# A change to a kernel

A Trainium2 kernel in raw Bass. Each change is traced through the code before it is run; then its result is given, and at the end why.

## The inputs

The reference program's inputs, by name, type and shape:

~~~text
L0_attn_x: float32 [16, 256, 128]
L0_attn_w_q: float32 [128, 1024]
L0_attn_w_k: float32 [128, 1024]
L0_attn_w_v: float32 [128, 2048]
L0_attn_w_a: float32 [128, 16]
L0_attn_w_b: float32 [128, 16]
L0_attn_w_g: float32 [128, 2048]
L0_attn_w_out: float32 [2048, 128]
L0_attn_A_log: float32 [16]
L0_attn_dt_bias: float32 [16]
L0_attn_conv_q: float32 [1024, 4]
L0_attn_conv_k: float32 [1024, 4]
L0_attn_conv_v: float32 [2048, 4]
L0_attn_norm_w: float32 [128]
L0_ffn_gate_w: float32 [8, 128]
L0_ffn_wg: float32 [8, 128, 176]
L0_ffn_wu: float32 [8, 128, 176]
L0_ffn_wd: float32 [8, 176, 128]
L0_ffn_swg: float32 [128, 352]
L0_ffn_swu: float32 [128, 352]
L0_ffn_swd: float32 [352, 128]
~~~

## The kernel

This version passes the check below. Parts that the changes do not touch are left out, as marked.

~~~python
from contextlib import ExitStack
import concourse.bass as bass
from concourse import mybir
F32 = mybir.dt.float32
I32 = mybir.dt.int32
ALU = mybir.AluOpType
ACT = mybir.ActivationFunctionType
AX_X = mybir.AxisListType.X
P = 128
HEADS = 16
DK = 64
DV = 128
TAPS = 4
TILES = 2
TOK = TILES * P
PAD = TAPS - 1
BLOCKS = 2 * HEADS * DK // P
QBLOCKS = BLOCKS // 2
GROUPS = 8
SUPERS = 4
# ... lines 21 to 23 left out
LEVELS = (16, 32)
EXPERTS = 8
INTER = 176
UNIT = 2 * INTER
CHUNKS = EXPERTS // 2 + 1
# ... lines 29 to 34 left out
C_ID, C_LE, C_GT, C_YM = 0, 128, 256, 384
C_IND = C_YM + 64 * len(LEVELS)
C_SUB = C_IND + 4 * HEADS - 2
C_END = C_SUB + SUB * SUB
def build_layer(nc, x, w_q, w_k, w_v, w_a, w_b, w_g, w_out, A_log, dt_bias, conv_q, conv_k, conv_v,
                norm_w, gate_w, wg, wu, wd, swg, swu, swd, consts, out):
    batches = x.shape[0]
    with ExitStack() as ctx:
# ... lines 43 to 47 left out
        w_val = sb("w_val", [P, HEADS * DV])
        w_gate = sb("w_gate", [P, HEADS * DV])
# ... lines 50 to 53 left out
        w_down = sb("w_down", [P, CHUNKS, 3, P])
# ... lines 55 to 61 left out
        ident = con[:, C_ID:C_ID + P]
        le_mask = con[:, C_LE:C_LE + P]
        gt_mask = con[:, C_GT:C_GT + P]
        xin = sb("xin", [P, TILES, P])
        xn = sb("xn", [P, TILES, P])
        xT = sb("xT", [P, TOK])
        qkT = sb("qkT", [P, BLOCKS, TOK])
        eb = sb("eb", [P, GROUPS, 4, P])
# ... lines 70 to 76 left out
        ktok = sb("ktok", [P, HEADS, DK])
# ... lines 78 to 81 left out
        x2 = sb("x2", [P, TILES, P])
        xn2 = sb("xn2", [P, TILES, P])
        sgate = sb("sgate", [P, TILES, HEADS, DV])
# ... lines 85 to 91 left out
        vT = flat_y.rearrange("p (j t) -> p j t", t=TOK)
        flat_ymid = ymid[:, :, :, :].rearrange("p s i t -> p (s i t)")
        gm = [flat_ymid[:, 512 * i:512 * (i + 1)].rearrange("p (h t) -> p h t", h=4) for i in range(2)]
        bm = [flat_ymid[:, 1024 + 512 * i:1024 + 512 * (i + 1)].rearrange("p (h t) -> p h t", h=4) for i in range(2)]
        oT = eb
        zf = [zbuf[:, i, :] for i in range(2)]
        zT = [zTbuf[:, i, :] for i in range(2)]
        hT = hTbuf[:, :]
# ... lines 100 to 115 left out
        def by_group(t, g):
            c, q, par = g // 4, (g % 4) // 2, g % 2
            v = t[:, c]
            v = v[:, 8 * q:8 * q + 8]
            if len(v.shape) == 3:
                return v.rearrange("p (k two) d -> p two k d", two=2)[:, par]
            return v.rearrange("p (k two) -> p two k", two=2)[:, par]
        def over_cols(v, n):
            return v.unsqueeze(2).broadcast_to([P, v.shape[1], n])
        def over_heads(v, n):
# ... lines 126 to 169 stand in the diff
            order += [("oT", g) for g in range(4, 8)] + [("attn", 1)]
            return order
        def assign(order):
# ... lines 173 to 178 stand in the diff
                n += 1
                fill_at[key] = (b, turns[b])
                turns[b] += 1
# ... lines 182 to 191 stand in the diff
        def bank(*key):
            return banks[fill_at[key][0]]
        def full(*key):
            return bank_filled[fill_at[key][0]]
        def await_fill(eng, *key):
            b, t = fill_at[key]
            eng.wait_ge(bank_filled[b], t + 1)
# ... lines 199 to 209 left out
        gm_ready = sem("gm_ready")
# ... lines 211 to 219 left out
        p_ready = sem("p_ready")
        kscale_ready = sem("kscale_ready")
# ... lines 222 to 226 left out
        v_tap3 = sem("v_tap3")
# ... lines 228 to 242 left out
        sgate_ready = sem("sgate_ready")
# ... lines 244 to 247 left out
        route_args = sem("route_args")
        route_exps = sem("route_exps")
        w_exp_ready = sem("w_exp_ready")
        sg_ready = sem("sg_ready")
        sgw_ready = sem("sgw_ready")
        z_ready = sem("z_ready")
        zT_ready = sem("zT_ready")
        out_ready = sem("out_ready")
# ... lines 256 to 260 left out
        zT_used = sem("zT_used")
# ... lines 262 to 275 left out
        read_by = {
# ... lines 277 to 279 left out
            "qk_": lambda g: (p_ready, g + 1), "ktok": lambda q: (ktok_ready, q + 1),
            "Y": lambda n, s: (y_masked, SUPERS * level(n) + s + 1),
            "TY": lambda n, s: (t_ready, SUPERS * level(n) + s + 1),
            "WY": lambda n, s: (w_ready, SUPERS * level(n) + s + 1),
            "Y64": lambda s: (y64_ready, s + 1), "W64": lambda s: (full_ready, s + 1),
# ... lines 285 to 293 stand in the diff
                what, *at = before[key]
                pe.wait_ge(*read_by[what](*at))
        def sm(i, n=32):
            return small[:, i, 0:TILES * n].rearrange("p (c n) -> p c n", c=TILES)
        ab_arg, ab_exp, abt1, abt2, abt3, abt4 = (sm(i) for i in range(6))
        g_tok, beta_tok, m_tok, b_tok = (sm(6 + i, HEADS) for i in range(4))
# ... lines 300 to 308 left out
        with nc.Block() as block:
            @block.sync
            def _(sp):
# ... lines 312 to 334 left out
            def _(act):
# ... lines 336 to 345 left out
            def _(dve):
# ... lines 347 to 353 left out
        def turn_of(b_in, b_out):
            attention, experts = b_in is not None, b_out is not None
            order = fill_order(attention, experts)
# ... lines 357 to 361 left out
            def tiles_of_seq(t, b):
                at = slice(b, b + 1) if isinstance(b, int) else bass.ds(b, 1)
                return t[at, :, :].rearrange("o (c p) d -> p (o c) d", p=P)
            with nc.Block() as block:
                @block.sync
                def _(sp):
                    if attention:
                        sp.dma_start(xin[:, :, :], tiles_of_seq(x, b_in)).then_inc(x_loaded, 16)
                        sp.wait_ge(nt_ready, GROUPS)
# ... lines 371 to 388 left out
                    if experts:
                        sp.wait_ge(out_ready, TILES)
                        sp.dma_start(tiles_of_seq(out, b_out), xn2[:, :, :]).then_inc(out_stored, 16)
                        sp.wait_ge(out_stored, 16)
                @block.tensor
                def _(pe):
                    T = nc.tensor
                    def mm(o, l, r, start=True, stop=True):
                        return T.matmul(o, l, r, start=start, stop=stop)
                    def experts_input():
# ... lines 399 to 402 left out
                        last.then_inc(full("hT", 0), 1)
                        claim(pe, "route", 0)
                        pe.wait_ge(hT_ready, 1)
                        for c in range(TILES):
                            last = mm(bank("route", 0)[:, EXPERTS * c:EXPERTS * (c + 1)], hT[:, c * P:(c + 1) * P], w_route[:, :])
                        last.then_inc(full("route", 0), 1)
# ... lines 409 to 449 stand in the diff
                    for c in range(TILES):
                        last = T.transpose(bank("xT", 0)[:, c * P:(c + 1) * P], xn[:, c, :], ident)
                    last.then_inc(full("xT", 0), 1)
                    claim(pe, "ab", 0)
                    pe.wait_ge(xT_ready, 1)
                    for c in range(TILES):
                        last = mm(bank("ab", 0)[:, 32 * c:32 * (c + 1)], xT[:, c * P:(c + 1) * P], w_ab[:, :])
                    last.then_inc(full("ab", 0), 1)
                    def project(what, i, w):
                        claim(pe, what, i)
                        for j in range(2):
                            last = mm(bank(what, i)[:, TOK * j:TOK * (j + 1)], w[:, (2 * i + j) * P:(2 * i + j + 1) * P], xT[:, :])
# ... lines 462 to 479 stand in the diff
                    for j in range(BLOCKS):
                        pe.wait_ge(sq_ready, j // 2 + 1)
                        at = C_IND + 2 * HEADS - 2 - 2 * j
                        last = mm(bank("norms", 0)[0:2 * HEADS, 0:TOK], con[:, at:at + 2 * HEADS], sq[:, j, :],
                                  start=(j == 0), stop=(j == BLOCKS - 1))
                    last.then_inc(full("norms", 0), 1)
                    claim(pe, "normsT", 0)
                    pe.wait_ge(norm_copied, 1)
                    for c in range(TILES):
# ... lines 489 to 494 stand in the diff
                    for g in range(GROUPS):
                        claim(pe, "kk", g)
                        pe.wait_ge(qk_ready, BLOCKS // 2)
                        for k, h in enumerate(heads_of(g)):
# ... lines 499 to 509 stand in the diff
                            last = mm(bank("qk_", g)[:, k * P:(k + 1) * P], head_T(h, g // 4, QBLOCKS), head_T(h, g // 4, 0))
                        last.then_inc(full("qk_", g), 1)
                    def fill_ktok(q):
                        claim(pe, "ktok", q)
                        for j in range(4):
                            last = T.transpose(bank("ktok", q)[:, j * P:(j + 1) * P], qkT[:, QBLOCKS + 4 * q + j, 0:P], ident)
                        last.then_inc(full("ktok", q), 1)
                    def fill_vt(i):
# ... lines 518 to 522 left out
                        last.then_inc(full("vt", i), 1)
                    def fill_Y(n, s):
# ... lines 525 to 527 left out
                        else:
                            pe.wait_ge(t_ready, SUPERS * (level(n) - 1) + s + 1)
# ... lines 530 to 534 left out
                        last.then_inc(full("Y", n, s), 1)
                    def fill_TY(n, s):
                        claim(pe, "TY", n, s)
                        pe.wait_ge(y_masked, SUPERS * level(n) + s + 1)
                        if level(n):
                            pe.wait_ge(w_ready, SUPERS * (level(n) - 1) + s + 1)
# ... lines 541 to 544 left out
                        last.then_inc(full("TY", n, s), 1)
                    def fill_WY(n, s):
# ... lines 547 to 551 left out
                        last.then_inc(full("WY", n, s), 1)
                    hi, lo_ = slice(HALF, P), slice(0, HALF)
                    done = SUPERS * (len(LEVELS) - 1)
                    def fill_Y64(s):
# ... lines 556 to 559 left out
                        last.then_inc(full("Y64", s), 1)
                    def fill_W64(s):
                        claim(pe, "W64", s)
                        pe.wait_ge(y64_ready, s + 1)
                        pe.wait_ge(w_ready, done + s + 1)
# ... lines 565 to 574 stand in the diff
                        pe.wait_ge(full_ready, g // 2 + 1)
                        if c == 0:
                            pe.wait_ge(r_ready, max(vt_order.index(2 * q), vt_order.index(2 * q + 1)) + 1)
                        else:
# ... lines 579 to 581 left out
                        last.then_inc(full("y", g), 1)
                    def attend(g):
                        claim(pe, "o", g)
                        pe.wait_ge(p_ready, g + 1)
# ... lines 586 to 588 left out
                        last.then_inc(full("o", g), 1)
                    def read_state(what, g, block0):
# ... lines 591 to 595 left out
                        last.then_inc(full(what, g), 1)
                    for g in range(4):
                        solve(g)
                    for q in range(2):
# ... lines 600 to 602 left out
                        for h in range(8 * q, 8 * q + 8):
                            po, j = DK * (h % 2), (h % 8) // 2
                            last = mm(bank("state", q)[po:po + DK, j * DV:(j + 1) * DV], ktok[:, h, :], ysol[:, 0, h, :])
                        last.then_inc(full("state", q), 1)
# ... lines 607 to 613 stand in the diff
                        attend(g)
                        read_state("qs", g, 0)
                    for c in range(TILES):
                        for g in range(4 * c, 4 * c + 4):
# ... lines 618 to 621 left out
                            last.then_inc(full("oT", g), 1)
# ... lines 623 to 628 left out
                        last.then_inc(full("attn", c), 1)
                @block.scalar
                def _(act):
                    A = nc.scalar
                    def copy_hT():
                        await_fill(act, "hT", 0)
                        A.activation(hT, bank("hT", 0)[:, 0:TOK], ACT.Copy).then_inc(hT_ready, 1)
# ... lines 636 to 662 stand in the diff
                    act.wait_ge(ab_args, 1)
                    A.activation(ab_exp, ab_arg, ACT.Exp, scale=-1.0).then_inc(ab_exps, 1)
                    def newest_tap(what, i, dst, first_block, done):
                        await_fill(act, what, i)
                        for j in range(2):
                            last = A.activation(dst[:, 2 * i + j, :], bank(what, i)[:, TOK * j:TOK * (j + 1)], ACT.Copy,
                                                scale=taps[:, first_block + 2 * i + j, TAPS - 1:TAPS])
                        last.then_inc(done, 1)
                    for i in range(BLOCKS // 2):
                        newest_tap("qk", i, qkT, 0, tap3_done)
                    for i in range(GROUPS):
# ... lines 674 to 708 stand in the diff
                                silu_v(silus)
                                silus += 1
                            await_fill(act, "vt", *at)
                            A.activation(vr[:, c, 4 * n:4 * n + 4, :].rearrange("p h d -> p (h d)"), bank("vt", *at)[:, :],
                                         ACT.Copy).then_inc(v_ready, 1)
                        elif what == "Y64":
                            s, = at
                            await_fill(act, "Y64", s)
                            A.activation(ymid[HALF:P, s, :, :].rearrange("p i t -> p (i t)"), bank("Y64", s)[HALF:P, :],
                                         ACT.Copy).then_inc(y64_ready, 1)
                        elif what == "W64":
                            s, = at
                            await_fill(act, "W64", s)
                            A.activation(nt[0:HALF, 2 * s:2 * s + 2, :, HALF:P].rearrange("p a k t -> p (a k) t"),
                                         bank("W64", s)[0:HALF, :].rearrange("p (i t) -> p i t", i=8),
                                         ACT.Copy).then_inc(full_ready, 1)
                    def copy_y(g):
                        await_fill(act, "y", g)
                        A.activation(by_group(ysol, g), bank("y", g)[:, :].rearrange("p (k d) -> p k d", k=4),
                                     ACT.Copy).then_inc(y_ready, 1)
                    def copy_o(g):
                        await_fill(act, "o", g)
                        A.activation(by_group(vr, g), bank("o", g)[:, :].rearrange("p (k d) -> p k d", k=4),
                                     ACT.Copy).then_inc(o_copied, 1)
# ... lines 733 to 740 left out
                    for q in range(2):
                        await_fill(act, "state", q)
                        A.activation(state[:, 4 * q:4 * q + 4, :].rearrange("p j d -> p (j d)"), bank("state", q)[:, :],
                                     ACT.Copy).then_inc(state_ready, 1)
# ... lines 745 to 753 left out
                    def copy_oT(g):
                        await_fill(act, "oT", g)
# ... lines 756 to 763 left out
                def _(dve):
                    V = nc.vector
                    steps = [0]
# ... lines 767 to 777 left out
                    def layernorm(src, dst, done):
# ... lines 779 to 781 left out
                        dve.wait_ge(dve_step, steps[0])
# ... lines 783 to 785 left out
                        dve.wait_ge(dve_step, steps[0])
# ... lines 787 to 797 left out
                    def route_logits():
                        await_fill(dve, "route", 0)
                        logits = bank("route", 0)[:, 0:TILES * EXPERTS].rearrange("p (c e) -> p c e", c=TILES)
                        row_max(rtmax, logits)
                        V.tensor_tensor(rt[0], logits, over_cols(rtmax, EXPERTS), ALU.subtract).then_inc(route_args, 1)
                    def route_weights():
# ... lines 804 to 816 left out
                        link(V.tensor_tensor(rt[3], rt[3], rt[5], ALU.add))
                        link(V.tensor_tensor(rt[3], rt[3], rt[2], ALU.mult))
                        row_sum(rtsum, rt[3])
                        link(V.tensor_scalar(rtsum, rtsum, 1e-20, None, ALU.add))
# ... lines 821 to 833 stand in the diff
                        route_weights()
                        for u in range(len(units)):
                            expert_unit(u)
                        expert_outputs()
# ... lines 838 to 842 left out
                    await_fill(dve, "ab", 0)
# ... lines 844 to 849 left out
                    def conv(what, i, dst, first_block, tap3, step, done):
                        await_fill(dve, what, i)
# ... lines 852 to 867 left out
                    def conv_v(i):
                        conv("v", i, vT, BLOCKS, v_tap3, v_conv_step, v_conv_done)
# ... lines 870 to 888 left out
                    V.tensor_tensor(g_tok, t3, over_heads(decay_row[:, :], TILES), ALU.mult).then_inc(g_ready, 1)
                    for i in range(2, BLOCKS // 2):
                        conv_qk(i)
                    await_fill(dve, "normsT", 0)
                    V.tensor_scalar(z_qk, bank("normsT", 0)[:, 0:64].rearrange("p (c n) -> p c n", c=TILES), L2_EPS, None,
                                    ALU.add).then_inc(norms_read, 1)
# ... lines 895 to 905 left out
                    for g in range(GROUPS):
                        dve.wait_ge(decay_ready, g + 1)
                        dve.wait_ge(bm_ready, g + 1)
                        V.tensor_tensor(eb[:, g], eb[:, g], bm[g % 2], ALU.mult).then_inc(B_ready, 1)
                        await_fill(dve, "kk", g)
                        dve.wait_ge(B_ready, g + 1)
                        V.scalar_tensor_tensor(out=nt[:, g], in0=bank("kk", g)[:, :].rearrange("p (k t) -> p k t", k=4),
                                               scalar=-1.0, in1=eb[:, g], op0=ALU.mult, op1=ALU.mult).then_inc(nt_ready, 1)
                    for g in range(4):
                        q, par = g // 2, g % 2
                        ks = kscale[:, 8 * q:8 * q + 8].rearrange("p (k two) -> p two k", two=2)[:, par]
                        V.tensor_copy(ks, eb[:, g, :, P - 1]).then_inc(kscale_ready, 1)
                    if experts:
                        route_weights()
                    conv_v(0)
                    link(V.tensor_copy(sub_w, con[:, C_SUB:C_END].rearrange("p (a b) -> p a b", a=SUB).unsqueeze(1)
# ... lines 922 to 928 stand in the diff
                                             sub_n[:, :, 0:i, i].unsqueeze(2).broadcast_to([P, 2, i, i]), ALU.mult))
# ... lines 930 to 955 stand in the diff
                            await_fill(dve, "ktok", q)
                            V.tensor_tensor(ktok[:, 8 * q:8 * q + 8, :], bank("ktok", q)[:, :].rearrange("p (h d) -> p h d", h=8),
                                            over_cols(kscale[:, 8 * q:8 * q + 8], DK), ALU.mult).then_inc(ktok_ready, 1)
                        elif what == "Y":
                            n, s = at
                            mask = con[:, C_YM + HALF * level(n):C_YM + HALF * (level(n) + 1)]
                            await_fill(dve, "Y", n, s)
                            V.tensor_tensor(ymid[:, s], as_halves(bank("Y", n, s)[:, :]), over_heads(mask, 8),
                                            ALU.mult).then_inc(y_masked, 1)
                        elif what == "TY":
                            n, s = at
                            await_fill(dve, "TY", n, s)
                            V.tensor_tensor(tinv[:, s], as_halves(bank("TY", n, s)[:, :]), tinv[:, s], ALU.add)\
                                .then_inc(t_ready, 1)
                        elif what == "WY":
                            n, s = at
                            await_fill(dve, "WY", n, s)
                            if n < LEVELS[-1]:
                                V.tensor_tensor(winv[:, s], as_halves(bank("WY", n, s)[:, :]), winv[:, s], ALU.add)\
                                    .then_inc(w_ready, 1)
                            else:
                                for lo in (0, HALF):
                                    r = slice(lo, lo + HALF)
                                    last = V.tensor_tensor(
                                        nt[r, 2 * s:2 * s + 2, :, lo:lo + HALF].rearrange("p a k t -> p (a k) t"),
                                        as_halves(bank("WY", n, s)[r, :]), winv[r, s], ALU.add)
                                last.then_inc(w_ready, 1)
                    for g in range(4, 8):
                        await_fill(dve, "ks", g)
                        dve.wait_ge(r_ready, GROUPS)
                        for k, h in enumerate(heads_of(g)):
                            last = V.scalar_tensor_tensor(out=vr[:, 1, h, :], in0=bank("ks", g)[:, k * P:(k + 1) * P],
# ... lines 988 to 993 stand in the diff
                        z, f = o_z[:, c, :], o_fac[:, c, :]
                        link(V.tensor_tensor(z, a, a, ALU.mult))
                        link(V.tensor_tensor(z, z, o_ssq[:, c, :], ALU.mult))
                        link(V.tensor_scalar(z, z, 1.0 / DV, RMS_EPS, ALU.mult, ALU.add))
                        rsqrt(f, z, nw2[:, 0:HEADS])
                        link(V.tensor_tensor(f, f, a, ALU.mult))
                    def gate(g):
                        c, q = g // 4, (g % 4) // 2
                        dve.wait_ge(sgate_ready, 4 * c + 2 * q + 2)
# ... lines 1003 to 1009 left out
                    for g in range(4, 8):
                        await_fill(dve, "qs", g)
# ... lines 1012 to 1020 left out
                    if experts:
                        dve.wait_ge(out_ready, TILES)
                    for c in range(TILES):
                        await_fill(dve, "attn", c)
                        V.tensor_tensor(x2[:, c, :], bank("attn", c)[:, 0:P], xin[:, c, :], ALU.add).then_inc(x2_done, 1)
                @block.gpsimd
                def _(pool):
                    G = nc.gpsimd
                    def expert_units():
                        pool.wait_ge(w_exp_ready, 1)
                        for u, (k, c) in enumerate(units):
                            pool.wait_ge(sg_ready, u + 1)
                            z = zf[u % 2].rearrange("p (e i) -> p e i", e=2)
                            G.tensor_tensor(z, z, over_cols(wexp[:, c, 2 * k:2 * k + 2], INTER), ALU.mult).then_inc(sgw_ready, 1)
                    if not attention:
                        expert_units()
# ... lines 1037 to 1053 stand in the diff
                            pool.wait_ge(B_ready, g - 1)
                        G.tensor_tensor(bm[g % 2], over_heads(le_mask, 4), over_cols(by_group(b_tok, g), P),
                                        ALU.mult).then_inc(bm_ready, 1)
                    if experts:
                        expert_units()
                    for j, i in enumerate(vt_order):
# ... lines 1060 to 1062 left out
                        G.tensor_tensor(v, v, over_cols(m_tok[:, c, 4 * n:4 * n + 4], DV), ALU.mult).then_inc(r_ready, 1)
# ... lines 1064 to 1072 left out
def layout_constants():
# ... lines 1074 to 1080 left out
    at = np.arange(4 * HEADS - 2)[None, :]
# ... lines 1082 to 1104 left out
~~~

## The check

Each version is built for the chip and then run in the instruction-level simulator with its race detector on. The run must end, and the outputs must be finite and agree with the reference within bounds. A version can fail by a data race, a semaphore race, a deadlock, NaN or inf, wrong values, a read of memory that it has not written, or a refusal by the build. The simulator fills memory that was never written with NaN and refuses most reads of bytes that still belong to an earlier tile. The race detector takes semaphore waits and drains, with what follows from them, as order. Queue order serves between TensorE's matmuls and transposes, except in the row-tile case below; on another engine it does not order a compute instruction's write after an earlier compute instruction's read, whatever the distance. It also counts as data races, when nothing orders them, two engines on one PSUM bank and 32-partition quadrant, reads included; two matmuls from different row tiles of one tiling mode into one bank and quadrant; and two Pool instructions in which different Q7 cores both read or both write the same 16 partitions, the cores being counted from each operand's start partition. A wait on an engine's compute instruction covers its earlier compute instructions. Most reads of SBUF or PSUM bytes last written under another tensor's name are refused, padding included.

## Change 1, to the kernel above

~~~diff
--- before.py
+++ after.py
@@ -126,44 +126,75 @@
             return v.unsqueeze(1).broadcast_to([P, n, v.shape[1]])
         banks = [ctx.enter_context(nc.psum_tensor(f"bank{i}", [P, 512], F32)) for i in range(8)]
         units = [(k, c) for k in range(CHUNKS) for c in range(TILES)]
-        def ffn_order():
-            out_ = [("down", 0), ("down", 1)]
+        def merges(experts):
+            pairs = []
+            for n in LEVELS:
+                pairs += [[("Y", n, s), ("Y", n, s + 1)] for s in range(0, SUPERS, 2)]
+                pairs += [[("TY", n, s), ("WY", n, s)] for s in range(SUPERS)]
+            after = [("vt", 0), ("vt", 4), ("v", 4), ("vt", 1), ("v", 5), ("vt", 5), ("v", 6), None, ("v", 7), ("vt", 2),
+                     ("vt", 6), None]
+            order = [("v", i) for i in range(4)] + [("gate", i) for i in range(GROUPS)]
+            if experts:
+                order += [("up", 0)]
+            for u, (pair, extra) in enumerate(zip(pairs, after), 1):
+                order += [pair[0]]
+                if experts and u <= len(units):
+                    order += [("weigh", u - 1)]
+                order += [pair[1]]
+                if experts:
+                    order += expert_steps(u)
+                if extra:
+                    order += [extra]
+                if experts and u == len(units) + 1:
+                    order += [("outputs",)]
+            order += [("Y64", s) for s in range(SUPERS)] + [("vt", 3), ("vt", 7)]
+            order += [("W64", 0), ("W64", 1), ("ktok", 0), ("W64", 2), ("W64", 3), ("ktok", 1)]
+            return order
+        def expert_steps(u):
+            out_ = []
+            if u < len(units):
+                out_ += [("up", u)]
+            if 1 <= u <= len(units):
+                out_ += [("flip", u - 1)]
+            if 2 <= u < len(units) + 2:
+                out_ += [("down", u - 2)]
+            return out_
+        def all_expert_steps():
+            out_ = []
             for u in range(len(units) + 2):
-                if u < len(units):
-                    out_ += [("up1", *units[u]), ("up2", *units[u])]
                 if 1 <= u <= len(units):
-                    out_ += [("zT", *units[u - 1])]
+                    out_ += [("weigh", u - 1)]
+                out_ += expert_steps(u)
             return out_
-        n1, n2 = LEVELS
-        merge_order = [
-            ("v", 1), ("v", 2), ("v", 3), ("vt", 0), ("Y", n1, 0), ("Y", n1, 1), ("vt", 4), ("Y", n1, 2), ("Y", n1, 3),
-            ("v", 4), ("TY", n1, 0), ("WY", n1, 0), ("vt", 1), ("TY", n1, 1), ("WY", n1, 1), ("vt", 5),
-            ("TY", n1, 2), ("WY", n1, 2), ("v", 5), ("TY", n1, 3), ("WY", n1, 3),
-            ("Y", n2, 0), ("ktok", 0), ("Y", n2, 1), ("Y", n2, 2), ("v", 6), ("Y", n2, 3),
-            ("TY", n2, 0), ("WY", n2, 0), ("vt", 2), ("TY", n2, 1), ("WY", n2, 1), ("v", 7), ("TY", n2, 2), ("WY", n2, 2),
-            ("vt", 6), ("TY", n2, 3), ("WY", n2, 3), ("ktok", 1), ("Y64", 0), ("qk_", 0), ("Y64", 1), ("qk_", 1),
-            ("Y64", 2), ("qk_", 2), ("vt", 3), ("Y64", 3), ("W64", 0), ("qk_", 3), ("W64", 1), ("vt", 7), ("qk_", 4),
-            ("W64", 2), ("qk_", 5), ("W64", 3), ("qk_", 6), ("qk_", 7)]
-        vt_order = [at for what, *at in merge_order if what == "vt"]
-        vt_order = [i for i, in vt_order]
+        vt_order = [i for what, i, *_ in merges(False) if what == "vt"]
+        def banks_of(steps):
+            out_ = []
+            for what, *at in steps:
+                if what == "up":
+                    out_ += [("up1", *at), ("up2", *at)]
+                elif what == "flip":
+                    out_ += [("zT", *at)]
+                elif what not in ("down", "weigh"):
+                    out_ += [(what, *at)]
+            return out_
         def fill_order(attention, experts):
             if not attention:
-                return [("hT", 0), ("route", 0)] + ffn_order()
+                return [("hT", 0), ("route", 0)] + [("down_", c) for c in range(TILES)] + banks_of(all_expert_steps())
             order = [("xT", 0), ("ab", 0)]
             order += [("qk", i) for i in range(BLOCKS // 2)]
-            order += [("gate", i) for i in range(GROUPS)]
-            order += [("gam", 0)] + [("decay", g) for g in range(GROUPS)]
+            order += [("gam", 0)] + [("decay", g) for g in range(4)]
             if experts:
                 order += [("hT", 0), ("route", 0)]
             order += [("norms", 0), ("normsT", 0)]
+            order += [("decay", g) for g in range(4, GROUPS)]
             order += [("kk", g) for g in range(GROUPS)]
-            order += [("v", 0)]
             if experts:
-                order += ffn_order()
-            order += merge_order
+                order += [("down_", c) for c in range(TILES)]
+            order += banks_of(merges(experts))
             order += [("y", g) for g in range(4)] + [("state", q) for q in range(2)]
             order += [("ks", g) for g in range(4, 8)]
-            order += [("o", g) for g in range(4)]
+            order += [("qk_", g) for g in range(4)] + [("o", g) for g in range(4)]
+            order += [("qk_", g) for g in range(4, 8)]
             order += [("y", g) for g in range(4, 8)]
             order += [(k, g) for g in range(4, 8) for k in ("o", "qs")]
             order += [("oT", g) for g in range(4)] + [("attn", 0)]
@@ -173,6 +204,9 @@
             fill_at, before, last_in, turns, held = {}, {}, {}, [0] * 8, {}
             n = 0
             for key in order:
+                if key[0] == "outputs":
+                    held = {}
+                    continue
                 while n % 8 in held:
                     n += 1
                 b = n % 8
@@ -182,10 +216,8 @@
                 if b in last_in:
                     before[key] = last_in[b]
                 last_in[b] = key
-                if key[0] == "down":
+                if key[0] == "down_":
                     held[b] = key
-                if key == ("zT", *units[-1]):
-                    held = {}
             return fill_at, before
         fill_at, before = {}, {}
         bank_filled = [sem(f"bank_filled{i}") for i in range(8)]
@@ -285,9 +317,8 @@
             "y": lambda g: (y_ready, g + 1), "state": lambda q: (state_ready, q + 1), "o": lambda g: (o_copied, g + 1),
             "ks": lambda g: (r1_ready, g - 3), "qs": lambda g: (o_ready, g - 3), "gate": lambda i: (sgate_ready, i + 1),
             "oT": lambda g: (oT_ready, g + 1), "attn": lambda c: (x2_done, c + 1), "hT": lambda i: (hT_ready, 1),
-            "route": lambda i: (route_args, 1), "down": lambda c: (out_ready, c + 1),
-            "up1": lambda k, c: (sg_ready, TILES * k + c + 1), "up2": lambda k, c: (z_ready, TILES * k + c + 1),
-            "zT": lambda k, c: (zT_ready, TILES * k + c + 1),
+            "route": lambda i: (route_args, 1), "down_": lambda c: (out_ready, c + 1),
+            "up1": lambda u: (sg_ready, u + 1), "up2": lambda u: (z_ready, u + 1), "zT": lambda u: (zT_ready, u + 1),
         }
         def claim(pe, *key):
             if key in before:
@@ -409,41 +440,36 @@
                     def up(u):
                         k, c = units[u]
                         for what, w in (("up1", w_up1), ("up2", w_up2)):
-                            claim(pe, what, k, c)
-                            mm(bank(what, k, c)[:, 0:UNIT], hT[:, c * P:(c + 1) * P],
-                               w[:, UNIT * k:UNIT * (k + 1)]).then_inc(full(what, k, c), 1)
+                            claim(pe, what, u)
+                            mm(bank(what, u)[:, 0:UNIT], hT[:, c * P:(c + 1) * P],
+                               w[:, UNIT * k:UNIT * (k + 1)]).then_inc(full(what, u), 1)
                     def flip(u):
                         k, c = units[u]
-                        claim(pe, "zT", k, c)
+                        claim(pe, "zT", u)
                         pe.wait_ge(z_ready, u + 1)
                         for j in range(3):
                             w = min(P, UNIT - j * P)
-                            last = T.transpose(bank("zT", k, c)[0:w, j * P:(j + 1) * P], zf[u % 2][:, j * P:j * P + w], ident)
-                        last.then_inc(full("zT", k, c), 1)
+                            last = T.transpose(bank("zT", u)[0:w, j * P:(j + 1) * P], zf[u % 2][:, j * P:j * P + w], ident)
+                        last.then_inc(full("zT", u), 1)
                     def down(u):
                         k, c = units[u]
                         pe.wait_ge(zT_ready, u + 1)
                         for j in range(3):
                             w = min(P, UNIT - j * P)
-                            last = mm(bank("down", c)[:, 0:P], zT[u % 2][0:w, j * P:(j + 1) * P], w_down[0:w, k, j, :],
+                            last = mm(bank("down_", c)[:, 0:P], zT[u % 2][0:w, j * P:(j + 1) * P], w_down[0:w, k, j, :],
                                       start=(k == 0 and j == 0), stop=(k == CHUNKS - 1 and j == 2))
                         if k == CHUNKS - 1:
-                            last.then_inc(full("down", c), 1)
+                            last.then_inc(full("down_", c), 1)
                         else:
                             last.then_inc(zT_used, 1)
-                    def expert_units():
-                        claim(pe, "down", 0)
-                        claim(pe, "down", 1)
-                        for u in range(len(units) + 2):
-                            if u < len(units):
-                                up(u)
-                            if 1 <= u <= len(units):
-                                flip(u - 1)
-                            if u >= 2:
-                                down(u - 2)
+                    fill = {"up": up, "flip": flip, "down": down}
                     if not attention:
                         experts_input()
-                        expert_units()
+                        for c in range(TILES):
+                            claim(pe, "down_", c)
+                        for what, *at in all_expert_steps():
+                            if what in fill:
+                                fill[what](*at)
                         return
                     claim(pe, "xT", 0)
                     pe.wait_ge(x_normed, 1)
@@ -462,18 +488,15 @@
                         last.then_inc(full(what, i), 1)
                     for i in range(BLOCKS // 2):
                         project("qk", i, w_qk)
-                    for i in range(GROUPS):
-                        c, n = i // 4, i % 4
-                        claim(pe, "gate", i)
-                        mm(bank("gate", i)[:, :], xT[:, c * P:(c + 1) * P],
-                           w_gate[:, 512 * n:512 * (n + 1)]).then_inc(full("gate", i), 1)
+                    def decays(g):
+                        claim(pe, "decay", g)
+                        pe.wait_ge(gm_ready, g + 1)
+                        mm(bank("decay", g)[:, :], gt_mask, gm[g % 2].rearrange("p h t -> p (h t)")).then_inc(full("decay", g), 1)
                     claim(pe, "gam", 0)
                     pe.wait_ge(g_ready, 1)
                     mm(bank("gam", 0)[:, 0:HEADS], le_mask, g_tok[:, 1, :]).then_inc(full("gam", 0), 1)
-                    for g in range(GROUPS):
-                        claim(pe, "decay", g)
-                        pe.wait_ge(gm_ready, g + 1)
-                        mm(bank("decay", g)[:, :], gt_mask, gm[g % 2].rearrange("p h t -> p (h t)")).then_inc(full("decay", g), 1)
+                    for g in range(4):
+                        decays(g)
                     if experts:
                         experts_input()
                     claim(pe, "norms", 0)
@@ -489,6 +512,8 @@
                         last = T.transpose(bank("normsT", 0)[:, 32 * c:32 * (c + 1)], norm_rows[:, c * P:(c + 1) * P],
                                            con[0:2 * HEADS, C_ID:C_ID + 2 * HEADS])
                     last.then_inc(full("normsT", 0), 1)
+                    for g in range(4, GROUPS):
+                        decays(g)
                     def head_T(h, c, block0):
                         po = DK * (h % 2)
                         return qkT[po:po + DK, block0 + h // 2, c * P:(c + 1) * P]
@@ -499,11 +524,16 @@
                             kT = head_T(h, g // 4, QBLOCKS)
                             last = mm(bank("kk", g)[:, k * P:(k + 1) * P], kT, kT)
                         last.then_inc(full("kk", g), 1)
-                    project("v", 0, w_val)
                     if experts:
-                        expert_units()
+                        for c in range(TILES):
+                            claim(pe, "down_", c)
                     def fill_v(i):
                         project("v", i, w_val)
+                    def fill_gate(i):
+                        c, n = i // 4, i % 4
+                        claim(pe, "gate", i)
+                        mm(bank("gate", i)[:, :], xT[:, c * P:(c + 1) * P],
+                           w_gate[:, 512 * n:512 * (n + 1)]).then_inc(full("gate", i), 1)
                     def fill_qk(g):
                         claim(pe, "qk_", g)
                         for k, h in enumerate(heads_of(g)):
@@ -565,10 +595,11 @@
                         for i in range(8):
                             last = mm(bank("W64", s)[lo_, HALF * i:HALF * (i + 1)], ymid[hi, s, i, :], nt[hi, 2 * s + i // 4, i % 4, hi])
                         last.then_inc(full("W64", s), 1)
-                    fill = {"v": fill_v, "vt": fill_vt, "Y": fill_Y, "TY": fill_TY, "WY": fill_WY, "Y64": fill_Y64,
-                            "W64": fill_W64, "qk_": fill_qk, "ktok": fill_ktok}
-                    for what, *at in merge_order:
-                        fill[what](*at)
+                    fill.update({"v": fill_v, "vt": fill_vt, "Y": fill_Y, "TY": fill_TY, "WY": fill_WY, "Y64": fill_Y64,
+                                 "W64": fill_W64, "ktok": fill_ktok, "gate": fill_gate})
+                    for what, *at in merges(experts):
+                        if what in fill:
+                            fill[what](*at)
                     def solve(g):
                         c, q = g // 4, (g % 4) // 2
                         claim(pe, "y", g)
@@ -607,7 +638,11 @@
                     for g in range(4, 8):
                         read_state("ks", g, QBLOCKS)
                     for g in range(4):
+                        fill_qk(g)
+                    for g in range(4):
                         attend(g)
+                    for g in range(4, 8):
+                        fill_qk(g)
                     for g in range(4, 8):
                         solve(g)
                     for g in range(4, 8):
@@ -636,27 +671,27 @@
                     def route_exp():
                         act.wait_ge(route_args, 1)
                         A.activation(rt[1], rt[0], ACT.Exp).then_inc(route_exps, 1)
-                    def expert_units():
-                        for u in range(len(units) + 1):
-                            if u < len(units):
-                                k, c = units[u]
-                                await_fill(act, "up1", k, c)
-                                if u >= 2:
-                                    await_fill(act, "zT", *units[u - 2])
-                                A.activation(zf[u % 2], bank("up1", k, c)[:, 0:UNIT], ACT.Silu).then_inc(sg_ready, 1)
-                            if u >= 1:
-                                k, c = units[u - 1]
-                                await_fill(act, "zT", k, c)
-                                if u - 1 >= 2:
-                                    act.wait_ge(zT_used, u - 2)
-                                A.activation(zT[(u - 1) % 2][:, 0:2 * P], bank("zT", k, c)[:, 0:2 * P], ACT.Copy)
-                                w = UNIT - 2 * P
-                                A.activation(zT[(u - 1) % 2][0:w, 2 * P:3 * P], bank("zT", k, c)[0:w, 2 * P:3 * P],
-                                             ACT.Copy).then_inc(zT_ready, 1)
+                    def silu_up(u):
+                        await_fill(act, "up1", u)
+                        if u >= 2:
+                            await_fill(act, "zT", u - 2)
+                        A.activation(zf[u % 2], bank("up1", u)[:, 0:UNIT], ACT.Silu).then_inc(sg_ready, 1)
+                    def copy_zT(u):
+                        await_fill(act, "zT", u)
+                        if u >= 2:
+                            act.wait_ge(zT_used, u - 1)
+                        A.activation(zT[u % 2][:, 0:2 * P], bank("zT", u)[:, 0:2 * P], ACT.Copy)
+                        w = UNIT - 2 * P
+                        A.activation(zT[u % 2][0:w, 2 * P:3 * P], bank("zT", u)[0:w, 2 * P:3 * P],
+                                     ACT.Copy).then_inc(zT_ready, 1)
                     if not attention:
                         copy_hT()
                         route_exp()
-                        expert_units()
+                        for what, *at in all_expert_steps():
+                            if what == "up":
+                                silu_up(*at)
+                            elif what == "flip":
+                                copy_zT(*at)
                         return
                     await_fill(act, "xT", 0)
                     A.activation(xT[:, :], bank("xT", 0)[:, 0:TOK], ACT.Copy).then_inc(xT_ready, 1)
@@ -674,35 +709,44 @@
                         act.wait_ge(conv_done, i + 1)
                         v = qkT[:, 2 * i:2 * i + 2, :]
                         A.activation(v, v, ACT.Silu).then_inc(qk_ready, 1)
-                        c, n = i // 4, i % 4
-                        await_fill(act, "gate", i)
-                        A.activation(sgate[:, c, 4 * n:4 * n + 4, :].rearrange("p h d -> p (h d)"), bank("gate", i)[:, :],
-                                     ACT.Silu).then_inc(sgate_ready, 1)
                     await_fill(act, "gam", 0)
                     A.activation(gamma, bank("gam", 0)[:, 0:HEADS], ACT.Exp).then_inc(gamma_ready, 1)
-                    for g in range(GROUPS):
+                    def decay_exp(g):
                         await_fill(act, "decay", g)
                         A.activation(eb[:, g, :, :].rearrange("p k t -> p (k t)"), bank("decay", g)[:, :],
                                      ACT.Exp).then_inc(decay_ready, 1)
+                    for g in range(4):
+                        decay_exp(g)
                     if experts:
                         copy_hT()
                     await_fill(act, "norms", 0)
                     A.activation(norm_rows[:, :], bank("norms", 0)[0:2 * HEADS, 0:TOK], ACT.Copy).then_inc(norm_copied, 1)
+                    for g in range(4, GROUPS):
+                        decay_exp(g)
                     if experts:
                         route_exp()
                     def silu_v(i):
                         act.wait_ge(v_conv_done, i + 1)
                         v = vT[:, 2 * i:2 * i + 2, :]
                         A.activation(v, v, ACT.Silu).then_inc(vT_ready, 1)
-                    newest_tap("v", 0, vT, BLOCKS, v_tap3)
-                    if experts:
-                        expert_units()
                     silus = 0
-                    for what, *at in merge_order:
+                    for what, *at in merges(experts):
                         if what == "v":
-                            newest_tap("v", at[0], vT, BLOCKS, v_tap3)
-                            silu_v(silus)
-                            silus += 1
+                            i, = at
+                            newest_tap("v", i, vT, BLOCKS, v_tap3)
+                            if i >= 4:
+                                silu_v(silus)
+                                silus += 1
+                        elif what == "gate":
+                            i, = at
+                            c, n = i // 4, i % 4
+                            await_fill(act, "gate", i)
+                            A.activation(sgate[:, c, 4 * n:4 * n + 4, :].rearrange("p h d -> p (h d)"), bank("gate", i)[:, :],
+                                         ACT.Silu).then_inc(sgate_ready, 1)
+                        elif what == "up":
+                            silu_up(*at)
+                        elif what == "flip":
+                            copy_zT(*at)
                         elif what == "vt":
                             c, n = at[0] // 4, at[0] % 4
                             while silus < 2 * n + 2:
@@ -821,13 +865,13 @@
                         link(V.reciprocal(rtsum, rtsum))
                         V.tensor_tensor(wexp[:, :, 0:EXPERTS], rt[3], over_cols(rtsum, EXPERTS), ALU.mult).then_inc(w_exp_ready, 1)
                     def expert_unit(u):
-                        await_fill(dve, "up2", *units[u])
+                        await_fill(dve, "up2", u)
                         dve.wait_ge(sgw_ready, u + 1)
-                        V.tensor_tensor(zf[u % 2], bank("up2", *units[u])[:, 0:UNIT], zf[u % 2], ALU.mult).then_inc(z_ready, 1)
+                        V.tensor_tensor(zf[u % 2], bank("up2", u)[:, 0:UNIT], zf[u % 2], ALU.mult).then_inc(z_ready, 1)
                     def expert_outputs():
                         for c in range(TILES):
-                            await_fill(dve, "down", c)
-                            V.tensor_tensor(xn2[:, c, :], bank("down", c)[:, 0:P], x2[:, c, :], ALU.add).then_inc(out_ready, 1)
+                            await_fill(dve, "down_", c)
+                            V.tensor_tensor(xn2[:, c, :], bank("down_", c)[:, 0:P], x2[:, c, :], ALU.add).then_inc(out_ready, 1)
                     if not attention:
                         layernorm(x2, xn2, x2_normed)
                         route_logits()
@@ -922,7 +966,6 @@
                                        .broadcast_to([P, 2, SUB, SUB])))
                     dve.wait_ge(sub_loaded, 16)
                     link(V.tensor_copy(sub_w[:, :, 0, 1], sub_n[:, :, 0, 1]))
-                    between = (3, 6, 9, 12, 14)
                     for i in range(2, SUB):
                         prod = sub_prod[:, 0:2 * i * i].rearrange("p (q c j) -> p q c j", q=2, c=i)
                         link(V.tensor_tensor(prod, sub_w[:, :, 0:i, 0:i],
@@ -930,26 +973,24 @@
                         ins = V.tensor_reduce(out=sub_w[:, :, 0:i, i], in_=prod, axis=AX_X, op=ALU.add)
                         if i < SUB - 1:
                             link(ins)
-                        if experts and i in between:
-                            expert_unit(between.index(i))
                     ins.then_inc(sub_solved, 1)
                     dve.wait_ge(sub_solved, 1)
                     V.tensor_copy(sub_t, sub_w.rearrange("p q a b -> p q b a")).then_inc(sub_solved, 1)
-                    if experts:
-                        for u in range(len(between), len(units)):
-                            expert_unit(u)
-                        expert_outputs()
                     def as_halves(t):
                         return t.rearrange("p (i t) -> p i t", i=8)
-                    for what, *at in merge_order:
+                    def weigh_qk(g):
+                        dve.wait_ge(kscale_ready, 4)
+                        await_fill(dve, "qk_", g)
+                        V.tensor_tensor(eb[:, g], bank("qk_", g)[:, :].rearrange("p (k t) -> p k t", k=4), eb[:, g],
+                                        ALU.mult).then_inc(p_ready, 1)
+                    for what, *at in merges(experts):
                         if what == "v":
-                            conv_v(*at)
-                        elif what == "qk_":
-                            g, = at
-                            dve.wait_ge(kscale_ready, 4)
-                            await_fill(dve, "qk_", g)
-                            V.tensor_tensor(eb[:, g], bank("qk_", g)[:, :].rearrange("p (k t) -> p k t", k=4), eb[:, g],
-                                            ALU.mult).then_inc(p_ready, 1)
+                            if at[0] > 0:
+                                conv_v(*at)
+                        elif what == "weigh":
+                            expert_unit(*at)
+                        elif what == "outputs":
+                            expert_outputs()
                         elif what == "ktok":
                             q, = at
                             dve.wait_ge(inv_stored, 32)
@@ -988,6 +1029,8 @@
                                                           scalar=neg_gamma[:, h:h + 1], in1=vr[:, 1, h, :],
                                                           op0=ALU.mult, op1=ALU.add)
                         last.then_inc(r1_ready, 1)
+                    for g in range(GROUPS):
+                        weigh_qk(g)
                     def factors(c):
                         dve.wait_ge(o_squares, 4 * c + 4)
                         a = rs_qk[:, c, 0:HEADS]
@@ -1037,17 +1080,21 @@
                         return
                     for t in (tinv, winv):
                         G.memset(t[:, :, :, :], 0.0).then_inc(inv_zeroed, 1)
+                    def keep_later(g):
+                        if g >= 2:
+                            await_fill(pool, "decay", g - 2)
+                        G.tensor_tensor(gm[g % 2], over_heads(le_mask, 4), over_cols(by_group(g_tok, g), P),
+                                        ALU.mult).then_inc(gm_ready, 1)
                     for i in range(BLOCKS // 2):
                         pool.wait_ge(qk_ready, i + 1)
                         G.tensor_tensor(sq[:, 2 * i:2 * i + 2, :], qkT[:, 2 * i:2 * i + 2, :], qkT[:, 2 * i:2 * i + 2, :],
                                         ALU.mult).then_inc(sq_ready, 1)
                         if i == 0:
                             pool.wait_ge(g_ready, 1)
-                        g = i
-                        if g >= 2:
-                            await_fill(pool, "decay", g - 2)
-                        G.tensor_tensor(gm[g % 2], over_heads(le_mask, 4), over_cols(by_group(g_tok, g), P),
-                                        ALU.mult).then_inc(gm_ready, 1)
+                        if i < 4:
+                            keep_later(i)
+                    for g in range(4, GROUPS):
+                        keep_later(g)
                     pool.wait_ge(b_ready, 1)
                     for g in range(GROUPS):
                         if g >= 2:
~~~

### Trace

1. The hunks, in order.
 - Lists: `merge_order` and `ffn_order` become `merges(experts)`, `expert_steps(u)`, `all_expert_steps()` and `banks_of`. `fill_order` moves gates, decays 4 to 7 and `qk_`.
 - `assign`: an `("outputs",)` entry releases held banks, and the held key is `down_`.
 - `read_by`: `up1`, `up2` and `zT` are keyed by unit, and `down_` is renamed.
 - PE: the expert functions use the new keys; gates leave the early part; decays split 4+4; the `down_` claims follow `kk`; `qk_` is filled around `attend`.
 - ACT: `silu_up`, `copy_zT` and gates run in the merge loop; `decay_exp` is split.
 - DVE: expert units leave the substitution loop, and `weigh_qk` for all g follows the `ks` loop.
 - Pool: `keep_later` is split 4+4.

2. List lengths. Each level gives 2 Y pairs and 4 TY/WY pairs, so 12 pairs; `after` has 12 entries, so `zip` drops nothing. `CHUNKS` = 5, so there are 10 units. `weigh` covers u-1 = 0..9. `up` 0 comes first and 1..9 follow; `flip` 0..9 at u = 1..10; `down` 0..9 at u = 2..11. `outputs` comes at u = 11, after `down` 9. v 0..3 then 4..7, vt 0,4,1,5,2,6,3,7, all four Y64 and W64, and ktok 0,1 each occur once. `vt_order` unpacks `what, i, *_` on `merges(False)`, which holds no one-element tuple.

3. Does PE issue fills in the order `assign` counted? PE goes xT, ab, qk 0..7, gam, decay 0..3, hT, route, norms, normsT, decay 4..7, kk, the two `down_` claims, the merges, y, state, ks, qk_ 0..3, o 0..3, qk_ 4..7, y 4..7. `fill_order` lists the same. `up` claims `up1` then `up2`, as `banks_of` expands it. `weigh` and `outputs` are not in `fill` and are skipped. The orders agree.

4. Banks with experts on: xT 0, ab 1, qk 2..7,0,1, gam 2, decay 0..3 in 3..6, hT 7, route 0, norms 1, normsT 2, decay 4..7 in 3..6, kk 7,0..6, `down_` 7 and 0. Suspicion: hT now claims bank 7 after qk 5, and route claims bank 0 after qk 6, so could DVE sit in `route_logits` before those convolutions? Its call is in left-out lines. In the passing order gate 5 to 7 reused the banks of qk 5 to 7 before route, so `route_logits` already had to follow those convolutions on DVE. The call did not move. No cycle comes from this.

5. The split decays. Pool does sq 0..3 with gm 0..3, then sq 4..7, then `keep_later(4..7)`. Trip g = 3 waits for decay 1, available after gm 1. PE norms needs sq 7, which no decay past 1 holds back. g = 6 waits for decay 4, which PE issues after normsT; normsT waits for `norm_copied`, which ACT gives after `decay_exp(0..3)` and `copy_hT`. None of these needs gm 6. PE decay 4 claims bank 3 from decay 0, read by `decay_ready` 1. ACT uses the same 4+4 order. gm[g % 2] is rewritten only after `await_fill(pool, "decay", g - 2)`. This closes.

6. Gates after v. v 0..3 take 1..4, gate 0,1 take 5,6, then 7 and 0 are held, so gate 2 takes 1 after v 0 and gate 5 takes 4 after v 3. DVE does `conv_v(0)` early and 1..3 at the head of its merge loop, after the substitution. ACT has issued taps 0..3 before gate 0, so DVE finds its taps. The substitution needs `nt_ready` 8 and the DMA, none of it behind a gate. `at[0] > 0` stops v 0 being convolved twice.

7. The value SiLUs. ACT does none for v 0..3; vt 0 does silus 0,1; v 4 does 2; vt 1 does 3; v 5, 6, 7 do 4, 5, 6; vt 3 does 7. Silu 2 after tap 4 needs conv 2, which DVE does before anything of step 1. The eight come once each and in order.

8. The expert pipeline, step u: pair[0], weigh u-1, pair[1], up u, flip u-1, down u-2.
 - First: DVE Y(16,0), then weigh 0, whose `up2` 0 and `sg_ready` 1 come before the pairs; Pool supplies `sgw_ready` 1. PE flip 0 waits `z_ready` 1.
 - Middle, u = 5: ACT `silu_up(5)` awaits zT 3, flipped at step 4. `copy_zT(4)` waits `zT_used` 3, from downs 0..2; down 2 stood in step 4.
 - Last: `copy_zT(9)` waits `zT_used` 8, and units 0..7 give exactly 8. Downs 8 and 9 increment their held banks instead.
 zf[u % 2] is overwritten only after flip u-2; zT only after down u-2. Both buffers close.

9. Can a claim in the six-bank ring wait on something later? Step 2 has six fills, so Y(16,2) waits Y(16,0), `up2` 2 waits `up2` 1 (`z_ready` 2, weigh 1 in the same step, whose inputs are earlier), zT 1 waits zT 0, vt 4 waits vt 0. Step 8 has no extra: in step 9 TY waits v 6, convolved at step 7; `up1` 9 waits Y(32,3); zT 8 waits `up2` 8, whose weigh 8 stands before it. In step 10 vt 2 waits `up2` 9, weighed there. In step 11 TY waits zT 8, and WY waits v 7, convolved at step 9. Every reader precedes its claimer.

10. The held banks. After `outputs`, `held = {}` but `last_in[7]` and `last_in[0]` still name `down_`, so the next users wait `out_ready` 1 and 2. DVE runs `expert_outputs` before pair 12, and its fills stand in PE steps 10 and 11. Nothing enters a held bank, so the `start=` flag on k = 0, j = 0 keeps its partial sum: the Trainium skill's PSUM page says a first matmul clears only its own bank and quadrants.

11. Is Pool a hidden link? It runs all ten scalings before the `r_ready` loop. The printed merge waits do not use `r_ready`; solve and the ks loop do, both after merging. Closed for the printed lines; `fill_vt`'s body is left out but its queue place relative to `r_ready` was already in the merge.

12. The late `qk_`. Counting from y 0: y 0..3, state 4,5, ks 6..9, qk_ 10..13, o 14..17, qk_ 18..21, y 22..25, o 4 at 26. qk_ 0 waits y 2; o 0 waits ks 4 (`r1_ready` 1); qk_ 4 waits qk_ 0 (`p_ready` 1); y 4 waits `o_copied` 1; o 4 waits `p_ready` 5. DVE finishes the ks loop, then weighs 0..7; weighing 4 needs PE past attend 3, which needs `p_ready` 4 only. ACT's state, y and o order is unchanged, and relative to it PE kept y, state, ks, o, y. No cycle.

13. Data around `eb`. `weigh_qk` waits `kscale_ready` 4, so the copies of `eb[:, g, :, P - 1]` are done. `oT = eb` is written after `await_fill(act, "oT", g)`, whose fills follow every `attend`, and each attend waited `p_ready`. `qkT` is still needed by `qs`, so its bytes are kept. `heads_of` keeps one parity per bank, judged by `by_group`, so one row tile writes a bank at a time, and reuse passes through a reader.

14. The substitution without expert units: `prod` is linked, the reduce is linked for i < SUB - 1, and the last increments `sub_solved`. The removed block carried only waits for its own units. `ktok` still waits `inv_stored` 32 and comes later than before.

15. Turns without attention: `all_expert_steps` puts weigh u-1 before up u; PE and ACT ignore it, and DVE runs units in order. The claim of `up2` 2 is met by `sg_ready` and, from u = 3 on, `up2` u claims by `z_ready`, whose producers need from PE only earlier work. With experts off, no bank is held and `outputs` is absent. Both close.

16. Remaining doubt: where `zbuf`, `zTbuf` and `hTbuf` live is left out, and the experts now overlap the merging. No printed line shows sharing. The riskiest new access is the `eb` rewrite after the ks loop, closed by `dve.wait_ge(kscale_ready, 4)` and `pe.wait_ge(p_ready, g + 1)`. The forecast is a pass.

Verdict before the run: it passes the check (chance of passing: 82 in 100).

### Result

The version passed the check.

## Why change 1 passed

A near version deadlocked:

~~~text
DeadlockException: Deadlock detected!
simulate(): machine quiescent with 49 timeline(s) still parked — deadlock:
  core 0 I-120: parked on SemWait { wait: SyncWait { sync_type: semaphore, id: 125, ant_name: Some("nt_ready"), wait_mode: sem_ge_imm, wait_value: Some(8), wait_reg: None }, receive_overhead_ns: 0 }
  core 0 I-1269: parked on SemWait { wait: SyncWait { sync_type: semaphore, id: 107, ant_name: Some("bank_filled7"), wait_mode: sem_ge_imm, wait_value: Some(2), wait_reg: None }, receive_overhead_ns: 8 }
[cut]
~~~

From that version to this one (the hunks that bear on the fault; 9 others are left out):

~~~diff
--- before.py
+++ after.py
@@ -1064,4 +1081,9 @@
                     for t in (tinv, winv):
                         G.memset(t[:, :, :, :], 0.0).then_inc(inv_zeroed, 1)
+                    def keep_later(g):
+                        if g >= 2:
+                            await_fill(pool, "decay", g - 2)
+                        G.tensor_tensor(gm[g % 2], over_heads(le_mask, 4), over_cols(by_group(g_tok, g), P),
+                                        ALU.mult).then_inc(gm_ready, 1)
                     for i in range(BLOCKS // 2):
                         pool.wait_ge(qk_ready, i + 1)
@@ -1070,9 +1092,8 @@
                         if i == 0:
                             pool.wait_ge(g_ready, 1)
-                        g = i
-                        if g >= 2:
-                            await_fill(pool, "decay", g - 2)
-                        G.tensor_tensor(gm[g % 2], over_heads(le_mask, 4), over_cols(by_group(g_tok, g), P),
-                                        ALU.mult).then_inc(gm_ready, 1)
+                        if i < 4:
+                            keep_later(i)
+                    for g in range(4, GROUPS):
+                        keep_later(g)
                     pool.wait_ge(b_ready, 1)
                     for g in range(GROUPS):
~~~

The easiest place to break is the join of the decay split with Pool's queue. PE now issues `for g in range(4, GROUPS): decays(g)` only after `norms` and `normsT`. The norms loop ends on `pe.wait_ge(sq_ready, j // 2 + 1)`, which reaches 8, so Pool must finish all eight squares without needing decay 4.

The passing version does so. `if i < 4: keep_later(i)` lets the square loop wait for decays 0 and 1 at most, and `for g in range(4, GROUPS): keep_later(g)` comes after the last square.

The near version kept `g = i` with `await_fill(pool, "decay", g - 2)` in that loop. At i = 6 Pool waits for decay 4, with square 7 behind it. Decay 4 stands behind norms on PE, and norms needs square 7: a cycle on every schedule.

The message fits. `nt_ready` 8 is sync's wait, never reached because the kk fills follow. In a turn without experts `norms` is the second fill of bank 7, so `bank_filled7` 2 is likely ACT's wait for it. With experts it would be hT. The message names neither engine nor key.

The rule is in the code: each engine's waits hold back its later instructions, and no producer may stand behind its own consumer.

The trace in hindsight. The forecast was right. Step 5 decided it: it set Pool's square and `keep_later` order against PE's norms and decays, the join the near version broke. It counted the banks with experts on; without experts decay 4 takes bank 1, after qk 7, which the trace did not count.

Step 12 is false in "which needs `p_ready` 4 only": o 3 is fill 17 and reuses the bank of ks 7, fill 9, so its claim also waits `r1_ready` 4. DVE supplies that before weighing, so the close stands.

The placement of `route_logits` (step 4), the body of `fill_vt` (11), `heads_of` (13) and the buffers' homes (16) rested on left-out lines. The pass settles these doubts for the simulator; the chip is not run.

To carry over. When part of a group of matmuls is moved behind another fill on PE, check that the engine feeding both does not wait for a moved fill before it has issued everything the fill in between needs.
